# A change to a kernel

A Trainium2 kernel in raw Bass. Each change is traced through the code before it is run; then its result is given, and at the end why.

## The inputs

From the reference program:

~~~python
kernel_name = 'mk_audio_tower_d1_tok_audfeat512_r4_6cce78'
~~~

The reference program's inputs, by name, type and shape:

~~~text
x: float32 [64, 750, 128]
L0_tok_W: float32 [128, 2048]
L0_tok_b: float32 [128]
L0_attn_gamma: float32 [128]
L0_attn_beta: float32 [128]
L0_attn_wq1: float32 [512, 128]
L0_attn_wqd: float32 [512, 3]
L0_attn_wk1: float32 [512, 128]
L0_attn_wkd: float32 [512, 3]
L0_attn_wv1: float32 [512, 128]
L0_attn_wvd: float32 [512, 3]
L0_attn_wout: float32 [128, 512]
L0_ffn_gate_weight: float32 [16, 128]
L0_ffn_w1: float32 [16, 512, 128]
L0_ffn_w2: float32 [16, 128, 512]
~~~

## The kernel

This version passes the check below. Parts that the changes do not touch are left out, as marked.

~~~python
from contextlib import ExitStack
import concourse.bass as bass
from concourse import mybir
F32 = mybir.dt.float32
F32R = mybir.dt.float32r
BF16 = mybir.dt.bfloat16
I32 = mybir.dt.int32
U32 = mybir.dt.uint32
ALU = mybir.AluOpType
ACT = mybir.ActivationFunctionType
AXX = mybir.AxisListType.X
B, T, D = 64, 750, 128
P, S = 16, 8
NT = 93
MR = NT + 1
H, DH = 8, 64
E, F = 16, 512
EPS = 1e-5
GB = 4
# ... lines 20 to 23 left out
GT = GB * NT
QB = H * DH // 128
NBLK = 3 * QB
# ... lines 27 to 35 left out
ESTRIDE = 32
C_IOTA, C_BASE, C_TILE, C_BLK, C_REP, C_END = 0, E, 2 * E, 2 * E + 1, 2 * E + 1 + GB, 2 * E + 1 + GB + 128
def build(nc, x, w_tok, b_tok, gamma, beta, wq, wk, wv, cq, ck, cv, w_out, w_gate, w1, w2,
# ... lines 39 to 41 left out
    with ctx:
        def sb(name, shape, dt=F32):
            return ctx.enter_context(nc.sbuf_tensor(name, shape, dt))
        def sem(name):
            return ctx.enter_context(nc.semaphore(name))
# ... lines 47 to 49 left out
        taps = sb("taps", [D, NBLK, 3])
        wout = sb("wout", [128, QB, D])
        wgate = sb("wgate", [D, E])
        w1s = sb("w1s", [D, E * F])
        ident = sb("ident", [128, 128])
        bias = sb("bias", [NT, 2, GT], BF16)
        ident16 = sb("ident16", [128, 128], BF16)
# ... lines 57 to 61 left out
        tokT = sb("tokT", [D, GT])
        resid = sb("resid", [NT, B * D])
# ... lines 64 to 69 left out
        xn = sb("xn", [NT, GB, D])
        xnT = sb("xnT", [D, GT])
        qkv = [sb(f"qkv{u}", [128, NBLK, GB, NT]) for u in range(2)]
        early = qkv[1][:].rearrange("p k b n -> p (k b n)")
        bias32, tri32 = early[:NT, 0:2 * GT], early[:NT, 2 * GT:2 * GT + NT]
# ... lines 75 to 86 stand in the diff
        veps2 = sb("veps2", [NT, GB])
        rstd2 = sb("rstd2", [NT, GB])
        nmean2 = sb("nmean2", [NT, GB])
        shift2 = sb("shift2", [NT, GB])
        hn = [sb(f"hn{u}", [NT, GB, D]) for u in range(2)]
        hnT = sb("hnT", [D, GT])
# ... lines 93 to 108 left out
        rw = sb("rw", [NT, GB, ESTRIDE])
# ... lines 110 to 122 left out
        OUT_ROWS = ((0, 80), (80, NT))
        AHEAD = 3
        late = [qkv[u][:].rearrange("p k b n -> p (k b n)") for u in range(2)]
# ... lines 126 to 135 left out
        with ExitStack() as phase1:
            def split_sb(name, shape):
                return tuple(phase1.enter_context(nc.sbuf_tensor(f"{name}_{part}", shape, F32R)) for part in ("hi", "lo"))
# ... lines 139 to 141 left out
            wqkv_hi, wqkv_lo = split_sb("wqkv", [D, NBLK, 128])
            xnT_hi, xnT_lo = zip(*(split_sb(f"xnT{u}", [D, GT]) for u in range(2)))
# ... lines 144 to 149 left out
        tab = spare[0:1, 500:500 + 2 * 128].bitcast(I32)
        ntl, mine, tend, past, pastt, invc = (spare[:, 400 + k * E:400 + (k + 1) * E] for k in range(6))
        psTP = ctx.enter_context(nc.psum_tensor("psTP", [128, 4, 512], F32))
        psSO = ctx.enter_context(nc.psum_tensor("psSO", [128, 4, 512], F32))
        psTok, psP, psV = psTP[:, 0, :], [psTP[:, 1, :], psTP[:, 2, :]], psTP[:, 3, :]
# ... lines 155 to 162 stand in the diff
        psOut = [psX4[:NT, :, :] for psX4 in psMix]
        psX = [psS[:, 0, :], psS[:, 1, :], psV, psTok]
        psUp = [psO[:, 0, :], psO[:, 1, :], psP[0], psP[1]]
        x_in = [sem(f"x_in{u}") for u in range(2)]
        small_in, attn_w_in, proj_w_in, expert_w_in, zero_tile_out = (
            sem("small_in"), sem("attn_w_in"), sem("proj_w_in"), sem("expert_w_in"), sem("zero_tile_out"))
        tok_w_in = [sem(f"tok_w_in{s}") for s in range(GB)]
        late_w_in = sem("late_w_in")
# ... lines 171 to 179 stand in the diff
            sem("ln_stat"), sem("ln_mv"), sem("ln_veps"), sem("ln_nmean"), sem("ln_rstd"), sem("ln_shift"), sem("xn_ready"))
        xnT_tr, xnT_evac, xnT_hi_done, xnT_lo_done = (
# ... lines 182 to 192 stand in the diff
        hnT_tr, hnT_evac, gate_mm, logit_copy, top_done, topi_done, idxf_done = (
            sem("hnT_tr"), sem("hnT_evac"), sem("gate_mm"), sem("logit_copy"), sem("top_done"),
            sem("topi_done"), sem("idxf_done"))
        hot_done, mask_done, gap_done, egap_done, wden_done, w0_done, w1_done = (
            sem("hot_done"), sem("mask_done"), sem("gap_done"), sem("egap_done"), sem("wden_done"),
            sem("w0_done"), sem("w1_done"))
        rank_mm, pos_done, base_done, sel_done, slotf_done, slot_done, wsel_done, rw_done = (
            sem("rank_mm"), sem("pos_done"), sem("base_done"), sem("sel_done"), sem("slotf_done"), sem("slot_done"),
            sem("wsel_done"), sem("rw_done"))
        rwT_tr, rwT_evac = sem("rwT_tr"), sem("rwT_evac")
        scattered = [sem(f"scattered{u}") for u in range(2)]
        dve_step, tcol_ready, table_mm, table_ready, tail_ready, tails_out = (
            sem("dve_step"), sem("tcol_ready"), sem("table_mm"), sem("table_ready"), sem("tail_ready"), sem("tails_out"))
        early_step, early_tcol, early_mm, early_table = (
            sem("early_step"), sem("early_tcol"), sem("early_mm"), sem("early_table"))
        xs_in = [sem(f"xs_in{k}") for k in range(NR)]
        xs_early = [sem(f"xs_early{k}") for k in range(NRE)]
        xs_tr, xs_evac, up_mm, silu_done, sum_mm = (
            sem("xs_tr"), sem("xs_evac"), sem("up_mm"), sem("silu_done"), sem("sum_mm"))
        w_dve_ready, w_act_ready, tile_sum, part_tr, part_evac, mean_ready, down_mm, y_evac, y_rep, ymix_ready = (
            sem("w_dve_ready"), sem("w_act_ready"), sem("tile_sum"), sem("part_tr"), sem("part_evac"), sem("mean_ready"),
            sem("down_mm"), sem("y_evac"), sem("y_rep"), sem("ymix_ready"))
        mean_zero, mix_mm, out_add = sem("mean_zero"), sem("mix_mm"), sem("out_add")
        out_done = [sem(f"out_done{p}") for p in range(2)]
        iota = misc[:NT, C_IOTA:C_IOTA + E]
        def heads(psum, width):
            return psum[:NT, :, 0:4 * width].rearrange("p a (h c) -> p a h c", c=width)
        def wait(eng, s, value):
            if isinstance(value, int) and value <= 0:
                return
            eng.wait_ge(s, value)
        passed = sem("passed")
        def wait_apart(eng, s, value):
            wait(eng, s, value)
            if not isinstance(value, int):
                eng.sem_inc(passed, 1)
        class Stage:
            def more(self, t, s):
                return not isinstance(t, int) or t * GB + s + 1 < NPIECE
# ... lines 232 to 247 left out
        def fetch_tiles(eng, first):
            eng.wait_ge(table_ready, 1)
            for u in range(2):
                eng.wait_ge(scattered[u], 16 * B)
# ... lines 252 to 299 left out
        def store(eng, part):
            lo, hi = OUT_ROWS[part]
# ... lines 302 to 309 left out
        def _(sp):
            def load(q, u):
                sp.dma_start(x_raw[u][:, :], x[:, bass.ds(q * PIECE, PIECE)]).then_inc(x_in[u], 16)
# ... lines 313 to 327 left out
            for dst, src in ((bias32[:, :], c_bias), (tri32[:, :], c_tri), (wout[:, :, :], w_out), (wgate[:, :], w_gate)):
                sp.dma_start(dst, src).then_inc(attn_w_in, 16)
# ... lines 330 to 335 left out
            sp.wait_ge(zeros_ready, 1)
            sp.dma_start(rows[E * CAP:ROWS, :], zeros[:, :]).then_inc(zero_tile_out, 16)
            fetch_early(sp, 0, NRE)
            sp.wait_ge(proj_mm, NG * NBLK)
# ... lines 340 to 347 left out
        def _(pe):
# ... lines 349 to 352 left out
            def tok_taps(t, s, first, count):
                if first == 0:
                    pe.wait_ge(x_lo_done, t * GB + (s + 1))
                    if isinstance(t, int) and t == 0:
                        pe.wait_ge(wtok_lo_done, s + 1)
                        pe.wait_ge(pads_ready, 4)
                    if s == 0:
                        wait(pe, tok_evac, t)
                for j in range(first, first + count):
                    at = (j // 2) * GM + j % 2
                    mm = split_product(psTok[:, 0:GM], wtok_hi[:, s, j, :], wtok_lo[:, s, j, :],
                                       x_hi[s % 2][:, at:at + GM], x_lo[s % 2][:, at:at + GM],
                                       start=(s == 0 and j == 0), stop=(s == GB - 1 and j == 3))
                if first + count == 4:
                    mm.then_inc(tap_mm, 1)
            def proj(t, u, f, k):
                if k == 0:
                    wait(pe, xnT_lo_done, t - 1)
                    if isinstance(t, int) and t == 2:
                        pe.wait_ge(wqkv_lo_done, 1)
                        pe.wait_ge(proj_w_in, 16 * 6)
                if k == 1 and f.norm:
                    wait(pe, res_evac, t)
                if k == 10 and f.norm:
                    wait(pe, xnT_evac, t)
                wait(pe, conv_done, (t - 2) * NBLK + (k - 1))
                split_product(psP[(k + 1) % 2][:, 0:GT], wqkv_hi[:, k, :], wqkv_lo[:, k, :], xnT_hi[u][:, :], xnT_lo[u][:, :],
                              start=True, stop=True).then_inc(proj_mm, 1)
# ... lines 381 to 393 left out
            def turn_quad(q):
                wait(pe, xs_evac, QUAD * q)
                for c in range(QUAD):
                    i = q * QUAD + c
                    pe.wait_ge(xs_early[i % NRE], 16 * (i // NRE + 1))
                    nc.tensor.transpose(psTok[:, c * 128:(c + 1) * 128], xsE[i % NRE][:, :], ident[:, :]).then_inc(xs_tr, 1)
            def up_quad(q, first, count):
                for c in range(first, first + count):
                    i = q * QUAD + c
                    weights_ready_early(i)
                    pe.wait_ge(xs_evac, QUAD * (q + 1))
                    wait(pe, silu_done, i - 1)
                    if i < 2:
                        pe.wait_ge(conv_done, NG * NBLK)
                    for j in range(FB):
# ... lines 409 to 447 stand in the diff
                            pe.wait_ge(small_in, 16 * 5)
                        wait(pe, conv_done, (t - 2) * NBLK)
                        for b in range(GB):
                            mm = nc.tensor.transpose(psP[0][:NT, b * D:(b + 1) * D], tokT[:, b * NT:(b + 1) * NT],
                                                     ident[:, :])
                        mm.then_inc(tok_tr, 1)
                    if f.tok:
# ... lines 455 to 516 stand in the diff
                            mm = nc.tensor.matmul(psGate[:, b * E:(b + 1) * E], hnT[:, b * NT:(b + 1) * NT],
                                                  wgate[:, :], start=True, stop=True)
                        mm.then_inc(gate_mm, 1)
                        if q is not None:
# ... lines 521 to 526 stand in the diff
                            nc.tensor.matmul(psRank[:, (b + 1) * E:].rearrange("p (b e) -> p b e", e=E), ones16[:, :NT], later,
                                             start=False, stop=(b == GB - 2))
                        for b in range(GB):
                            mm = nc.tensor.matmul(psTot, ones16[:, :], mask[:, b * E:(b + 1) * E],
                                                  start=(b == 0), stop=(b == GB - 1))
                        mm.then_inc(rank_mm, 1)
                        if q is not None:
                            up_quad(q - 1, 2, 2)
                            turn_quad(q)
                    if f.tok:
                        tok_taps(t, s, 3, 1)
                    if f.proj:
# ... lines 539 to 546 stand in the diff
                        mm.then_inc(out_mm, 1)
                    if q is not None and s == 0:
                        up_quad(q, 0, QUAD)
                    if isinstance(t, int) and t == NG and s == 1:
                        pe.wait_ge(early_tcol, 1)
                        for c in range(2):
                            mm = nc.tensor.matmul(psTok[0:1, c * 128:(c + 1) * 128], tcol_e[:, c:c + 1], ident[:, :],
# ... lines 554 to 558 left out
            pe.wait_ge(rwT_evac, NG)
            for c in range(2):
                mm = nc.tensor.matmul(psV[0:1, c * 128:(c + 1) * 128], tcol[:, c:c + 1], ident[:, :],
                                      start=True, stop=True)
            mm.then_inc(table_mm, 1)
            def turn(r, k):
# ... lines 565 to 567 left out
                nc.tensor.transpose(psX[k % NX][:, 0:128], xs[k % NR][:, :], ident[:, :]).then_inc(xs_tr, 1)
# ... lines 569 to 614 left out
            nc.tensor.matmul(psV[:, 128:256], misc[:, C_REP:C_REP + 128], ysb[:, :], start=True,
# ... lines 616 to 626 left out
        def _(ac):
            for s in range(GB):
                ac.dma_start(wtok_raw[:, s, :, :], w_tok[:, s, :, :]).then_inc(tok_w_in[s], 16)
            def high(q, u):
                wait(ac, tap_mm, q - 1)
                nc.scalar.activation(x_hi[u][:, 0:PIECE], x_raw[u][:, :], ACT.Copy).then_inc(x_hi_done, 1)
            def tap2(t, u, k):
                wait(ac, proj_mm, (t - 2) * NBLK + (k + 1))
                if k == 0 and isinstance(t, int) and t == 2:
                    ac.wait_ge(taps_ready, 1)
                    ac.wait_ge(wqkv_lo_done, 1)
                nc.scalar.activation(qkv[u][:, k, :, :], psP[(k + 1) % 2][:, 0:GT].rearrange("p (b n) -> p b n", n=NT),
                                     ACT.Copy, scale=taps[:, k, 2:3]).then_inc(tap2_done, 1)
            ac.wait_ge(x_in[0], 16)
            high(0, 0)
            for s in range(GB):
                ac.wait_ge(tok_w_in[s], 16)
                nc.scalar.activation(wtok_hi[:, s, :, :], wtok_raw[:, s, :, :], ACT.Copy).then_inc(wtok_hi_done, 1)
            def normalise(g, rstd, shift, dst, s_shift, s_done):
                wait_apart(ac, s_shift, g + 1)
                for b in range(GB):
# ... lines 648 to 653 stand in the diff
                nc.scalar.activation(xsQ[q % 2][:, :], psTok[:, :], ACT.Copy).then_inc(xs_evac, QUAD)
            def silu_quad(q, first, count):
                for c in range(first, first + count):
                    i = q * QUAD + c
# ... lines 658 to 660 left out
                    if copies_early(i + NX) if i + NX < EARLY else copies(i + NX):
                        expert(ac, lambda d, w: nc.scalar.activation(d, w, ACT.Copy), i + NX, i + NX, w_act_ready)
            def step(t, u, f):
                for s in range(GB):
# ... lines 665 to 695 stand in the diff
                        nc.scalar.activation(xnT[:, :], psP[1][:, 0:GT], ACT.Identity, bias=bet[:, 0:1],
# ... lines 697 to 705 stand in the diff
                        wait(ac, scattered[u], (t - u - 4) * (16 * GB))
                        normalise(t - 4, rstd2, shift2, hn[u], ln2_shift, hn_ready)
# ... lines 708 to 722 stand in the diff
                    if isinstance(t, int) and t == NG + 2 and s == 3:
                        ac.wait_ge(early_table, 1)
                        ac.wait_ge(expert_w_in, 16 * 2 * GB)
                        ac.wait_ge(v_tr, (NG - 1) * GB)
                        ac.wait_ge(s_mm, (NG - 1) * GB)
                        for k in range(NX):
                            if copies_early(k):
                                expert(ac, lambda d, w: nc.scalar.activation(d, w, ACT.Copy), k, k, w_act_ready)
                    if f.gate and s == 3:
                        wait(ac, gap_done, t - 3)
                        nc.scalar.activation(egap[:, :], gap[:, :], ACT.Exp).then_inc(egap_done, 1)
                    if q == 2:
                        silu_quad(q - 1, 0, QUAD)
                        quad_copy(q)
                    if f.proj:
                        tap2(t, u, 3 * s + 2)
                    if isinstance(t, int) and t == 1 and s == 1:
                        ac.wait_ge(proj_w_in, 16 * 6)
                        nc.scalar.activation(wqkv_hi[:, :, :], wqkv_raw[:, :, :], ACT.Copy).then_inc(wqkv_hi_done, 1)
                    if isinstance(t, int) and t == 0 and s == GB - 1:
                        ac.wait_ge(small_in, 16 * 5)
                    if f.tok and s == GB - 1:
                        wait(ac, tap_mm, t * GB + GB)
                        wait(ac, tok_tr, t)
                        nc.scalar.activation(tokT[:, :].rearrange("p (b n) -> p b n", n=NT),
                                             psTok[:, 0:GM].rearrange("p (b n) -> p b n", n=MR)[:, :, 0:NT], ACT.Identity,
                                             bias=btok[:, 0:1]).then_inc(tok_evac, 1)
# ... lines 750 to 755 left out
            def xs_copy(i, k):
                ac.wait_ge(xs_tr, i + 1)
                wait(ac, up_mm, i - (NX - 1))
                nc.scalar.activation(xsT[k][:, :], psX[k][:, 0:128], ACT.Copy).then_inc(xs_evac, 1)
            def tile(r, k):
# ... lines 761 to 764 left out
                if exists(i + NX) and copies(k + NX):
                    expert(ac, lambda d, w: nc.scalar.activation(d, w, ACT.Copy), i + NX, k + NX, w_act_ready)
            for q in LAST_QUADS:
                if q == LAST_QUADS[0]:
                    quad_copy(q)
# ... lines 770 to 772 left out
                if q + 1 in LAST_QUADS:
                    quad_copy(q + 1)
# ... lines 775 to 777 left out
            silu_quad(LAST_QUADS[-1], 2, 1)
            xs_copy(EARLY + 2, 2)
            silu_quad(LAST_QUADS[-1], 3, 1)
            run_tiles(ac, tile)
# ... lines 782 to 789 stand in the diff
            for buf in x_hi + x_lo:
                nc.vector.tensor_copy(buf[:, PIECE:PIECE + 2], zeros[:, 0:2]).then_inc(pads_ready, 1)
            for s in range(GB):
                dve.wait_ge(wtok_hi_done, s + 1)
                nc.vector.tensor_tensor(wtok_lo[:, s, :, :], wtok_raw[:, s, :, :], wtok_hi[:, s, :, :].bitcast(F32),
                                        ALU.subtract).then_inc(wtok_lo_done, 1)
            dve.wait_ge(small_in, 16 * 5)
            nc.vector.tensor_copy(base[0][:, :], misc[:, C_BASE:C_BASE + E]).then_inc(consts_ready, 1)
            dve.wait_ge(rwzero_ready, 1)
            dve.wait_ge(consts_ready, 1)
            def conv(t, u, k):
                src = psP[(k + 1) % 2][:, 0:GT].rearrange("p (b n) -> p b n", n=NT)
                dst = qkv[u][:, k, :, :]
                wait(dve, tap2_done, (t - 2) * NBLK + (k + 1))
                nc.vector.scalar_tensor_tensor(dst[:, :, 1:NT], src[:, :, 0:NT - 1], taps[:, k, 1:2], dst[:, :, 1:NT],
                                               ALU.mult, ALU.add).then_inc(tap1_done, 1)
                wait(dve, tap1_done, (t - 2) * NBLK + (k + 1))
                nc.vector.scalar_tensor_tensor(dst[:, :, 2:NT], src[:, :, 0:NT - 2], taps[:, k, 0:1], dst[:, :, 2:NT],
                                               ALU.mult, ALU.add).then_inc(conv_done, 1)
# ... lines 809 to 821 left out
            def early_piece(s):
                tile_no = misc[:, C_TILE:C_TILE + 1]
                if s == 0:
                    dve.wait_ge(base_done, FULL_AFTER)
# ... lines 826 to 836 left out
                if s == 2:
# ... lines 838 to 842 left out
                    nc.vector.tensor_scalar(tcol_e[:, 1:2], tcol_e[:, 3:4], float(F), None, ALU.mult).then_inc(early_tcol, 1)
                if s == 3:
                    early_link(nc.vector.tensor_scalar(tcol_e[:, 5:6], tile_no, float(EARLY), None, ALU.is_lt))
                    early_link(nc.vector.tensor_tensor(tcol_e[:, 5:6], tcol_e[:, 5:6], tcol_e[:, 3:4], ALU.mult))
                    early_link(nc.vector.tensor_tensor(used_e[:, :], tend_e[:, :], fl_e[:, :], ALU.subtract))
                    early_link(nc.vector.tensor_scalar(used_e[:, :], used_e[:, :], float(EARLY), None, ALU.min))
                    early_link(nc.vector.tensor_scalar(tend_e[:, :], tend_e[:, :], float(EARLY), None, ALU.min))
                    early_link(nc.vector.tensor_tensor(used_e[:, :], tend_e[:, :], used_e[:, :], ALU.subtract))
            def tile_total(i, src):
                wait_apart(dve, silu_done, i + 1)
                nc.vector.tensor_reduce(part[:, bass.ds(i, 1), :].rearrange("p i j -> p (i j)"),
                                        src[:, :].rearrange("p (j n) -> p j n", n=128), AXX, ALU.add)\
                    .then_inc(tile_sum, 1)
            def first_weights():
                dve.wait_ge(expert_w_in, 16 * 2 * GB)
                dve.wait_ge(v_tr, (NG - 1) * GB)
# ... lines 859 to 867 left out
            def step(t, u, f):
                for s in range(GB):
                    n = (t - 3) * GB + s
                    prev = f.attn and s > 0 or f.last and s == 0
                    q = quad(t, s)
                    if f.scat and s == 0:
                        place(t - 5, 1 - u)
                    if f.gate and s == 1:
                        wait(dve, res_add, (t - 3) * GB)
                        stats(t - 4, stat2, mv2, ln2_stat, ln2_mv)
                        if not f.attn:
                            sum_quad(0)
                    if f.gate and s == 3:
                        choose(t - 4)
                    if f.norm and s == 2:
                        wait(dve, res_evac, t)
# ... lines 884 to 915 stand in the diff
                        conv(t, u, 3 * s + 1)
                    if f.proj:
                        conv(t, u, 3 * s + 2)
                    if isinstance(t, int) and t == NG + 2 and s == 3:
                        first_weights()
                    if prev:
                        dve.wait_ge(out_mm, n)
                        res = resid[:, bass.ds((n - 1) * D, D)]
                        nc.vector.tensor_tensor(res, psWout, res, ALU.add).then_inc(res_add, 1)
                    if f.gate and s == 2:
                        route(t - 4)
                    if isinstance(t, int) and t == NG + 3 and s == 0:
                        nc.vector.memset(mean[:, :, :], 0.0).then_inc(mean_zero, 1)
                    if isinstance(t, int) and t == NG - 1:
                        early_piece(s)
                    if isinstance(t, int) and t == NG and s == 2:
                        dve.wait_ge(early_mm, 1)
                        nc.vector.tensor_copy(tab_e[:, :], psTok[0:1, 0:2 * 128]).then_inc(early_table, 1)
            def route(g):
                wait(dve, gate_mm, g + 1)
                nc.vector.tensor_copy(logit[:, :, :].rearrange("p b e -> p (b e)"), psGate).then_inc(logit_copy, 1)
                wait_apart(dve, logit_copy, g + 1)
# ... lines 938 to 944 left out
                nc.vector.tensor_tensor(gap[:, :], top[:, :, 1], top[:, :, 0], ALU.subtract).then_inc(gap_done, 1)
            def choose(g):
# ... lines 947 to 949 left out
                nc.vector.tensor_tensor(hot[:, :, :], iota.unsqueeze(1).broadcast_to([NT, 2 * GB, E]),
                                        idxf[:, :, :].rearrange("p k b -> p (k b)").unsqueeze(2)
                                        .broadcast_to([NT, 2 * GB, E]), ALU.is_equal).then_inc(hot_done, 1)
# ... lines 953 to 955 left out
            def rank(g, u):
                wait(dve, rank_mm, g + 1)
                was = base[u]
                nc.vector.tensor_tensor(pos[:, :].rearrange("p (b e) -> p b e", e=E),
                                        psRank.rearrange("p (b e) -> p b e", e=E),
                                        was[:NT, :].unsqueeze(1).broadcast_to([NT, GB, E]), ALU.add)\
                    .then_inc(pos_done, 1)
                nc.vector.tensor_tensor(base[1 - u][:, :], was[:, :], psTot, ALU.add).then_inc(base_done, 1)
            def place(g, u):
# ... lines 965 to 967 left out
                nc.vector.reciprocal(wts[:, 0, :], wden[:, :]).then_inc(w0_done, 1)
                wait(dve, pos_done, g + 1)
# ... lines 970 to 974 left out
                nc.vector.tensor_tensor(wts[:, 1, :], egap[:, :], wts[:, 0, :], ALU.mult).then_inc(w1_done, 1)
                wait(dve, sel_done, g + 1)
                nc.vector.tensor_reduce(slotf[:, :], sel[:, :, :], AXX, ALU.add).then_inc(slotf_done, 1)
                wait(dve, w1_done, g + 1)
                nc.vector.tensor_tensor(wsel[:, :, :], hot[:, :, :],
                                        wts[:, :, :].rearrange("p k b -> p (k b)").unsqueeze(2)
                                        .broadcast_to([NT, 2 * GB, E]), ALU.mult).then_inc(wsel_done, 1)
# ... lines 982 to 984 left out
                wait(dve, rwT_evac, g)
                nc.vector.tensor_tensor(rw[:, :, 0:E], wsel[:, 0:GB, :], wsel[:, GB:, :], ALU.add).then_inc(rw_done, 1)
                wait(dve, base_done, g + 1)
# ... lines 988 to 1022 left out
            nc.vector.tensor_copy(tab[:, :], psV[0:1, 0:2 * 128]).then_inc(table_ready, 1)
# ... lines 1024 to 1042 left out
            nc.vector.tensor_copy(ymix[:, :], psV[:, 128:256]).then_inc(ymix_ready, 1)
# ... lines 1044 to 1049 left out
        def _(pool):
# ... lines 1051 to 1054 left out
            def constants():
                pool.wait_ge(small_in, 16 * 5)
                pool.wait_ge(attn_w_in, 16 * 4)
                nc.gpsimd.tensor_copy(bias[:, :, :].rearrange("p a n -> p (a n)"), bias32[:, :]).then_inc(bias_cast, 1)
                nc.gpsimd.tensor_copy(ident16[:, :], ident[:, :]).then_inc(bias_cast, 1)
                nc.gpsimd.tensor_copy(tri[:, :], tri32[:, :]).then_inc(bias_cast, 1)
                nc.gpsimd.memset(ones16[:, :], 1.0).then_inc(bias_cast, 1)
# ... lines 1062 to 1064 left out
            def step(t, u, f):
                for s in range(GB):
# ... lines 1067 to 1070 left out
                    if f.norm and s == 2:
# ... lines 1072 to 1080 left out
                        nc.gpsimd.tensor_tensor(shift[:, :], nmean[:, :], rstd[:, :], ALU.mult).then_inc(ln_shift, 1)
                    if f.gate and s == 1:
# ... lines 1083 to 1091 left out
                        nc.gpsimd.tensor_tensor(shift2[:, :], nmean2[:, :], rstd2[:, :], ALU.mult).then_inc(ln2_shift, 1)
                    if f.tok and f.more(t, s):
                        low(t * GB + (s + 1), (s + 1) % 2)
                    if isinstance(t, int) and t == 2 and s == 0:
                        constants()
                    if isinstance(t, int) and 4 <= t <= 5:
# ... lines 1098 to 1100 left out
                    if f.norm and s == 3:
                        wait(pool, xnT_hi_done, t)
                        nc.gpsimd.tensor_tensor(xnT_lo[1 - u][:, :], xnT[:, :], xnT_hi[1 - u][:, :].bitcast(F32), ALU.subtract)\
                            .then_inc(xnT_lo_done, 1)
                    if f.scat and f.attn:
                        scatter(t - 5, u, 2 * s, 2)
                    if f.scat and f.gate and not f.attn and s == 1:
# ... lines 1108 to 1118 left out
def kernel(**inputs):
    import numpy as np
    import concourse.bacc as bacc
    from concourse.bass_utils import run_bass_kernel_spmd
    x = np.asarray(inputs["x"])
    padded = np.zeros((B, MR * S, D), x.dtype)
    padded[:, :T] = x
    def w(name):
        return np.asarray(inputs[name])
    def blocks(a):
        return a.T.reshape(D, QB, 128)
# ... lines 1130 to 1136 stand in the diff
    misc[:, C_TILE] = np.arange(128)
    misc[:, C_BLK:C_BLK + GB] = np.arange(128)[:, None] // ESTRIDE == np.arange(GB)
    misc[:, C_REP:C_REP + 128] = np.arange(128)[None, :] % ESTRIDE == np.arange(128)[:, None] % ESTRIDE
    data = {
        "x": padded.reshape(NG, GB, MR, S, D).transpose(4, 0, 3, 1, 2).reshape(D, B * S * MR),
# ... lines 1142 to 1147 left out
        "w_out": w("L0_attn_wout").T.reshape(QB, 128, D).transpose(1, 0, 2),
# ... lines 1149 to 1151 left out
        "c_ident": np.eye(128, dtype=np.float32),
        "c_bias": alibi.reshape(NT, 2 * GT).astype(np.float32),
        "c_tri": (i < j).astype(np.float32),
# ... lines 1155 to 1158 left out
    for name, a in data.items():
        a = np.ascontiguousarray(a)
        arrays[f"in_{name}"] = a
        args.append(nc.dram_tensor(f"in_{name}", a.shape, mybir.dt.from_np(a.dtype), kind="ExternalInput").ap())
    args.append(nc.dram_tensor("out_0", (B, NT, D), F32, kind="ExternalOutput").ap())
# ... lines 1164 to 1166 left out
~~~

## The check

Each version is built for the chip and then run in the instruction-level simulator with its race detector on. The run must end, and the outputs must be finite and agree with the reference within bounds. A version can fail by a data race, a semaphore race, a deadlock, NaN or inf, wrong values, a read of memory that it has not written, or a refusal by the build. The simulator fills memory that was never written with NaN and refuses most reads of bytes that still belong to an earlier tile.

## Change 1, to the kernel above

~~~diff
--- before.py
+++ after.py
@@ -75,12 +75,11 @@
         early0 = qkv[0][:].rearrange("p k b n -> p (k b n)")
         wtok_raw = early0[:, 0:P * D].rearrange("p (s j e) -> p s j e", s=GB, j=4)
         wqkv_raw = early0[:, P * D:P * D + NBLK * 128].rearrange("p (k c) -> p k c", c=128)
-        vrow = [sb(f"vrow{u}", [NT, H, DH + 1]) for u in range(2)]
-        rmax = sb("rmax", [NT, 2, 4])
-        shifted = sb("shifted", [NT, 2, 4, NT])
+        vrow = [sb(f"vrow{u}", [NT, H, DH]) for u in range(2)]
+        rmin = sb("rmin", [NT, 2, 4])
+        prob = sb("prob", [NT, 2, 4, NT])
         probT = sb("probT", [NT, 2, 4, NT])
         rden = sb("rden", [NT, 2, 4])
-        attn = sb("attn", [NT, H * DH])
         attnT = sb("attnT", [128, QB, NT])
         stat2 = sb("stat2", [NT, GB, 6])
         mv2 = sb("mv2", [NT, GB, 2])
@@ -155,8 +154,9 @@
         psS, psO = psSO[:, 0:2, :], psSO[:, 2:4, :]
         psMix = [psTP, psSO]
         psWout = psO[:NT, 0, 384:512]
-        psTot = psO[:, 0, 264:264 + E]
+        psTot = psO[:, 1, 0:E]
         psRT = psV[:, 384:384 + NT]
+        psPT = [psO[:NT, 0, 0:GT], psV[:NT, 0:GT]]
         psHn = psO[:, 1, 0:GT]
         psGate = psO[:NT, 1, 384:448]
         psRank = psO[:NT, 1, 448:512]
@@ -171,9 +171,8 @@
         wtok_hi_done, wtok_lo_done, wqkv_hi_done, wqkv_lo_done, pads_ready = (
             sem("wtok_hi_done"), sem("wtok_lo_done"), sem("wqkv_hi_done"), sem("wqkv_lo_done"), sem("pads_ready"))
         half_ready = sem("half_ready")
-        consts_ready, zeros_ready, taps_ready, bias_cast, vones_ready, rwzero_ready = (
-            sem("consts_ready"), sem("zeros_ready"), sem("taps_ready"), sem("bias_cast"),
-            sem("vones_ready"), sem("rwzero_ready"))
+        consts_ready, zeros_ready, taps_ready, bias_cast, rwzero_ready = (
+            sem("consts_ready"), sem("zeros_ready"), sem("taps_ready"), sem("bias_cast"), sem("rwzero_ready"))
         x_hi_done, x_lo_done = sem("x_hi_done"), sem("x_lo_done")
         tap_mm, tok_evac, tok_tr, res_evac = sem("tap_mm"), sem("tok_evac"), sem("tok_tr"), sem("res_evac")
         ln_stat, ln_mv, ln_veps, ln_nmean, ln_rstd, ln_shift, xn_ready = (
@@ -182,11 +181,11 @@
             sem("xnT_tr"), sem("xnT_evac"), sem("xnT_hi_done"), sem("xnT_lo_done"))
         proj_mm, tap2_done, tap1_done, conv_done = (
             sem("proj_mm"), sem("tap2_done"), sem("tap1_done"), sem("conv_done"))
-        v_tr, v_evac, s_mm, max_done, shift_done = (
-            sem("v_tr"), sem("v_evac"), sem("s_mm"), sem("max_done"), sem("shift_done"))
-        p_tr, p_evac, pv_mm, den_done, norm_done = (
-            sem("p_tr"), sem("p_evac"), sem("pv_mm"), sem("den_done"), sem("norm_done"))
-        a_tr, a_evac, out_mm, res_add = sem("a_tr"), sem("a_evac"), sem("out_mm"), sem("res_add")
+        v_tr, v_evac, s_mm, min_done, exp_done = (
+            sem("v_tr"), sem("v_evac"), sem("s_mm"), sem("min_done"), sem("exp_done"))
+        rden_done, prob_ready, p_tr, p_evac, pv_mm = (
+            sem("rden_done"), sem("prob_ready"), sem("p_tr"), sem("p_evac"), sem("pv_mm"))
+        a_evac, out_mm, res_add = sem("a_evac"), sem("out_mm"), sem("res_add")
         ln2_stat, ln2_mv, ln2_veps, ln2_nmean, ln2_rstd, ln2_shift, hn_ready = (
             sem("ln2_stat"), sem("ln2_mv"), sem("ln2_veps"), sem("ln2_nmean"), sem("ln2_rstd"), sem("ln2_shift"),
             sem("hn_ready"))
@@ -409,39 +408,70 @@
                         mm = nc.tensor.matmul(psP[i % 2][:, j * 128:(j + 1) * 128], wtile[i % NX][:, j * 128:(j + 1) * 128],
                                               xsQ[q % 2][:, c * 128:(c + 1) * 128], start=True, stop=True)
                     mm.then_inc(up_mm, 1)
+            def scores(t, u, s, n):
+                if s == 0:
+                    wait(pe, conv_done, (t - 3) * NBLK + 2 * QB)
+                    if isinstance(t, int) and t == 3:
+                        pe.wait_ge(bias_cast, 4)
+                        pe.wait_ge(attn_w_in, 16 * 4)
+                wait(pe, exp_done, n * 2)
+                for a in range(2):
+                    nc.tensor.matmul(psS[:NT, a, 0:4 * NT], ident16[:NT, :NT], bias[:, a, :],
+                                     start=True, stop=False, skip_group_check=True)
+                for hh in range(4):
+                    for a in range(2):
+                        lo = 64 * a
+                        mm = nc.tensor.matmul(psS[:NT, a, hh * NT:(hh + 1) * NT],
+                                              qkv[1 - u][lo:lo + 64, hh, s, :], qkv[1 - u][lo:lo + 64, QB + hh, s, :],
+                                              start=False, stop=True, skip_group_check=True)
+                mm.then_inc(s_mm, 1)
+            def turn_prob(n):
+                pe.wait_ge(prob_ready, n)
+                wait(pe, a_evac, n - 1)
+                pe.wait_ge(v_evac, n)
+                for a in range(2):
+                    for hh in range(4):
+                        mm = nc.tensor.transpose(psPT[a][:, hh * NT:(hh + 1) * NT], prob[:, a, hh, :], ident[:NT, :NT])
+                    mm.then_inc(p_tr, 1)
+            def turn_values(t, u, f, s, n):
+                if s == 0:
+                    pe.wait_ge(conv_done, (t - 2) * NBLK)
+                wait(pe, p_evac, n * 2)
+                if f.scat and s == 1:
+                    wait(pe, rwT_evac, t - 4)
+                for j in range(QB):
+                    mm = nc.tensor.transpose(psV[:NT, j * 128:(j + 1) * 128],
+                                             qkv[1 - u][:, 2 * QB + j, s, :], ident[:, :])
+                mm.then_inc(v_tr, 1)
+            def weigh(s, n):
+                pe.wait_ge(p_evac, n * 2)
+                pe.wait_ge(v_evac, n)
+                for hh in range(4):
+                    for a in range(2):
+                        mm = nc.tensor.matmul(psO[64 * a:64 * a + 64, 0, hh * NT:(hh + 1) * NT],
+                                              vrow[(s + 1) % 2][:, 2 * hh + a, :], probT[:, a, hh, :],
+                                              start=True, stop=True)
+                mm.then_inc(pv_mm, 1)
             def step(t, u, f):
                 for s in range(GB):
                     n = (t - 3) * GB + s
                     prev = f.attn and s > 0 or f.last and s == 0
                     q = quad(t, s)
+                    if f.attn:
+                        scores(t, u, s, n)
+                    if f.proj:
+                        proj(t, u, f, 3 * s)
                     if prev:
-                        pe.wait_ge(shift_done, n)
-                        for a in range(2):
-                            for hh in range(4):
-                                mm = nc.tensor.transpose(psS[:NT, a, hh * NT:(hh + 1) * NT], shifted[:, a, hh, :],
-                                                         ident[:NT, :NT])
-                            mm.then_inc(p_tr, 1)
+                        turn_prob(n)
                     if f.gate and s == 2:
                         wait(pe, hn_ready, t - 3)
-                        wait(pe, norm_done, n - 1 if f.attn else B)
+                        wait(pe, base_done, t - 4)
                         for b in range(GB):
                             mm = nc.tensor.transpose(psHn[:, b * NT:(b + 1) * NT], hn[u][:, b, :],
                                                      ident[:NT, :NT])
                         mm.then_inc(hnT_tr, 1)
                     if q is not None and s == 2:
                         turn_quad(q)
-                    if f.proj and s == 0:
-                        proj(t, u, f, 3 * s)
-                    if f.attn:
-                        if s == 0:
-                            pe.wait_ge(conv_done, (t - 2) * NBLK)
-                        wait(pe, a_evac, n - 1)
-                        for j in range(QB):
-                            mm = nc.tensor.transpose(psV[:NT, j * 128:(j + 1) * 128],
-                                                     qkv[1 - u][:, 2 * QB + j, s, :], ident[:, :])
-                        mm.then_inc(v_tr, 1)
-                    if f.proj and s > 0:
-                        proj(t, u, f, 3 * s)
                     if f.norm and s == 0:
                         wait(pe, tok_evac, t)
                         if isinstance(t, int) and t == 1:
@@ -455,62 +485,27 @@
                         tok_taps(t, s, 0, 1)
                     if q is not None and s == 0:
                         turn_quad(q)
-                    if prev:
-                        pe.wait_ge(p_evac, n * 2)
-                        pe.wait_ge(v_evac, n)
-                        wait(pe, norm_done, n - 1)
-                        wait(pe, res_add, n - 1)
-                        if f.gate and s == 2:
-                            wait(pe, hnT_evac, t - 3)
-                        if f.gate and s == 3:
-                            wait(pe, logit_copy, t - 3)
-                        if f.scat and s == 0:
-                            wait(pe, pos_done, t - 4)
-                        for h in range(H):
-                            mm = nc.tensor.matmul(psO[:NT, h // 4, (h % 4) * (DH + 1):(h % 4 + 1) * (DH + 1)],
-                                                  probT[:, h % 2, h // 2, :], vrow[(s + 1) % 2][:, h, :],
-                                                  start=True, stop=True)
-                        mm.then_inc(pv_mm, 1)
+                    if f.attn:
+                        turn_values(t, u, f, s, n)
                     if f.norm and s == 3:
                         wait(pe, xn_ready, t)
                         wait(pe, conv_done, (t - 2) * NBLK + 9)
                         for b in range(GB):
                             mm = nc.tensor.transpose(psP[1][:, b * NT:(b + 1) * NT], xn[:, b, :], ident[:NT, :NT])
                         mm.then_inc(xnT_tr, 1)
-                    if f.attn:
-                        if s == 0 and isinstance(t, int) and t == 3:
-                            pe.wait_ge(bias_cast, 4)
-                            pe.wait_ge(attn_w_in, 16 * 4)
-                        wait(pe, p_evac, n * 2)
-                        for a in range(2):
-                            nc.tensor.matmul(psS[:NT, a, 0:4 * NT], ident16[:NT, :NT], bias[:, a, :],
-                                             start=True, stop=False, skip_group_check=True)
-                        for hh in range(4):
-                            for a in range(2):
-                                lo = 64 * a
-                                mm = nc.tensor.matmul(psS[:NT, a, hh * NT:(hh + 1) * NT],
-                                                      qkv[1 - u][lo:lo + 64, hh, s, :], qkv[1 - u][lo:lo + 64, QB + hh, s, :],
-                                                      start=False, stop=True, skip_group_check=True)
-                        mm.then_inc(s_mm, 1)
+                    if f.tok:
+                        tok_taps(t, s, 1, 1)
+                    if prev:
+                        weigh(s, n)
                     if f.proj:
                         proj(t, u, f, 3 * s + 1)
                     if f.tok:
-                        tok_taps(t, s, 1, 2)
-                    if f.attn and prev:
-                        pe.wait_ge(v_evac, n + 1)
+                        tok_taps(t, s, 2, 1)
                     if f.scat and s == 0:
                         wait(pe, rw_done, t - 4)
-                        wait(pe, a_evac, n - 1 if prev else B)
-                        mm = nc.tensor.transpose(psRT, rw[:, :, :].rearrange("p b e -> p (b e)"),
-                                                 ident[:NT, :NT])
-                        if not prev:
-                            mm.then_inc(rwT_tr, 1)
-                    if prev:
-                        pe.wait_ge(norm_done, n)
-                        for j in range(QB):
-                            mm = nc.tensor.transpose(psV[:, j * NT:(j + 1) * NT], attn[:, j * 128:(j + 1) * 128],
-                                                     ident[:NT, :NT])
-                        mm.then_inc(a_tr, 1)
+                        wait(pe, v_evac, n + 1 if f.attn else B)
+                        nc.tensor.transpose(psRT, rw[:, :, :].rearrange("p b e -> p (b e)"),
+                                            ident[:NT, :NT]).then_inc(rwT_tr, 1)
                     if f.gate and s == 2:
                         wait(pe, hnT_evac, t - 3)
                         for b in range(GB):
@@ -521,6 +516,7 @@
                             up_quad(q, 0, 2)
                     if f.gate and s == 3:
                         wait(pe, mask_done, t - 3)
+                        wait(pe, pos_done, t - 4)
                         nc.tensor.matmul(psRank[:, :], tri[:, :], mask[:, :], start=True, stop=False)
                         for b in range(GB - 1):
                             later = mask[:, b * E:(b + 1) * E].unsqueeze(1).broadcast_to([NT, GB - 1 - b, E])
@@ -539,8 +535,7 @@
                         proj(t, u, f, 3 * s + 2)
                     if prev:
                         pe.wait_ge(a_evac, n)
-                        if f.gate and s == 3:
-                            wait(pe, base_done, t - 3)
+                        wait(pe, res_add, n - 1)
                         for j in range(QB):
                             mm = nc.tensor.matmul(psWout, attnT[:, j, :], wout[:, j, :],
                                                   start=(j == 0), stop=(j == QB - 1))
@@ -648,6 +643,12 @@
                     i = nc.scalar.activation(dst[:, b, :], resid[:, bass.ds(g * (GB * D) + b * D, D)], ACT.Identity,
                                              bias=shift[:, b:b + 1], scale=rstd[:, b:b + 1])
                 i.then_inc(s_done, 1)
+            def exponentials(a):
+                for hh in range(4):
+                    i = nc.scalar.activation(prob[:, a, hh, :], psS[:NT, a, hh * NT:(hh + 1) * NT], ACT.Exp,
+                                             bias=rmin[:, a, hh:hh + 1], scale=-1.0,
+                                             accum_out=psS[:NT, a, 4 * NT + hh:4 * NT + hh + 1])
+                i.then_inc(exp_done, 1)
             def quad_copy(q):
                 ac.wait_ge(xs_tr, QUAD * (q + 1))
                 wait(ac, up_mm, QUAD * (q - 1))
@@ -665,31 +666,34 @@
                     n = (t - 3) * GB + s
                     prev = f.attn and s > 0 or f.last and s == 0
                     q = quad(t, s)
-                    if prev:
-                        wait(ac, pv_mm, n - 1)
-                        for a in range(2):
-                            ac.wait_ge(p_tr, n * 2 - 1 + a)
-                            nc.scalar.activation(probT[:, a, :, :].rearrange("p h n -> p (h n)"),
-                                                 psS[:NT, a, 0:4 * NT], ACT.Exp).then_inc(p_evac, 1)
-                    if f.gate and s == 2:
-                        wait(ac, hnT_tr, t - 3)
-                        nc.scalar.activation(hnT[:, :], psHn, ACT.Copy).then_inc(hnT_evac, 1)
-                    if f.attn:
-                        ac.wait_ge(v_tr, n + 1)
-                        wait(ac, pv_mm, n - 1)
-                        if isinstance(t, int) and t == 3 and s == 0:
-                            ac.wait_ge(vones_ready, 2)
-                        nc.scalar.activation(vrow[s % 2][:, :, 0:DH],
-                                             psV[:NT, :].rearrange("p (h d) -> p h d", d=DH), ACT.Copy)\
-                            .then_inc(v_evac, 1)
-                    if q == 0 or q == 1:
-                        quad_copy(q)
                     if f.proj:
                         tap2(t, u, 3 * s)
                     if f.norm and s == 0:
                         wait(ac, tok_tr, t)
                         nc.scalar.activation(resid[:, bass.ds((t - 1) * (GB * D), GB * D)], psP[0][:NT, :],
                                              ACT.Copy).then_inc(res_evac, 1)
+                    if f.tok and f.more(t, s):
+                        ac.wait_ge(x_in[(s + 1) % 2], t * (16 * GB // 2) + (16 * ((s + 1) // 2) + 16))
+                        high(t * GB + (s + 1), (s + 1) % 2)
+                    if prev:
+                        wait(ac, pv_mm, n - 1)
+                        for a in range(2):
+                            ac.wait_ge(p_tr, n * 2 - 1 + a)
+                            nc.scalar.activation(probT[:, a, :, :].rearrange("p h n -> p (h n)"), psPT[a],
+                                                 ACT.Copy).then_inc(p_evac, 1)
+                    if f.gate and s == 2:
+                        wait(ac, hnT_tr, t - 3)
+                        nc.scalar.activation(hnT[:, :], psHn, ACT.Copy).then_inc(hnT_evac, 1)
+                    if f.attn:
+                        ac.wait_ge(min_done, n + 1)
+                        wait(ac, p_tr, n * 2)
+                        exponentials(0)
+                        ac.wait_ge(v_tr, n + 1)
+                        wait(ac, pv_mm, n - 1)
+                        nc.scalar.activation(vrow[s % 2][:, :, :].rearrange("p h d -> p (h d)"), psV[:NT, :], ACT.Copy)\
+                            .then_inc(v_evac, 1)
+                    if q == 0 or q == 1:
+                        quad_copy(q)
                     if f.norm and s == 3:
                         wait(ac, xnT_tr, t)
                         wait(ac, xnT_lo_done, t - 1)
@@ -697,9 +701,8 @@
                                              scale=gam[:, 0:1]).then_inc(xnT_evac, 1)
                         wait(ac, xnT_evac, t)
                         nc.scalar.activation(xnT_hi[1 - u][:, :], xnT[:, :], ACT.Copy).then_inc(xnT_hi_done, 1)
-                    if f.tok and f.more(t, s):
-                        ac.wait_ge(x_in[(s + 1) % 2], t * (16 * GB // 2) + (16 * ((s + 1) // 2) + 16))
-                        high(t * GB + (s + 1), (s + 1) % 2)
+                    if f.attn:
+                        exponentials(1)
                     if f.norm and s == 2:
                         normalise(t - 1, rstd, shift, xn, ln_shift, xn_ready)
                     if f.gate and s == 1:
@@ -708,15 +711,12 @@
                     if f.proj:
                         tap2(t, u, 3 * s + 1)
                     if f.scat and s == 0:
-                        if prev:
-                            ac.wait_ge(a_tr, n)
-                        else:
-                            ac.wait_ge(rwT_tr, 1)
+                        wait(ac, rwT_tr, t - 4)
                         nc.scalar.activation(rwT[:, bass.ds((t - 5) * NT, NT)], psRT, ACT.Copy).then_inc(rwT_evac, 1)
                     if prev:
-                        ac.wait_ge(a_tr, n)
+                        ac.wait_ge(pv_mm, n)
                         wait(ac, out_mm, n - 1)
-                        nc.scalar.activation(attnT[:, :, :].rearrange("p j n -> p (j n)"), psV[:, 0:GT],
+                        nc.scalar.activation(attnT[:, :, :].rearrange("p j n -> p (j n)"), psO[:, 0, 0:GT],
                                              ACT.Copy).then_inc(a_evac, 1)
                     if q == 0:
                         silu_quad(q, 0, QUAD)
@@ -782,8 +782,6 @@
             store(ac, 1)
         @block.vector
         def _(dve):
-            for u in range(2):
-                nc.vector.memset(vrow[u][:, :, DH:DH + 1], 1.0).then_inc(vones_ready, 1)
             nc.vector.memset(zeros[:, :], 0.0).then_inc(zeros_ready, 1)
             nc.vector.memset(rw[:, :, :], 0.0).then_inc(rwzero_ready, 1)
             dve.wait_ge(zeros_ready, 1)
@@ -884,32 +882,24 @@
                         stats(t - 1, stat, mv, ln_stat, ln_mv)
                     if isinstance(t, int) and t == 1 and s == 2:
                         dve.wait_ge(proj_w_in, 16 * 6)
-                        nc.vector.tensor_scalar(taps[:, 0:QB, :], taps[:, 0:QB, :], float(DH) ** -0.5, None,
+                        nc.vector.tensor_scalar(taps[:, 0:QB, :], taps[:, 0:QB, :], -float(DH) ** -0.5, None,
                                                 ALU.mult).then_inc(taps_ready, 1)
                         dve.wait_ge(wqkv_hi_done, 1)
                         nc.vector.tensor_tensor(wqkv_lo[:, :, :], wqkv_raw[:, :, :], wqkv_hi[:, :, :].bitcast(F32),
                                                 ALU.subtract).then_inc(wqkv_lo_done, 1)
                         dve.wait_ge(taps_ready, 1)
+                    if f.attn:
+                        dve.wait_ge(s_mm, n + 1)
+                        nc.vector.tensor_reduce(rmin[:, :, :], heads(psS, NT), AXX, ALU.min).then_inc(min_done, 1)
                     if f.proj:
                         conv(t, u, 3 * s)
-                    if prev:
-                        o = heads(psO, DH + 1)
-                        dve.wait_ge(pv_mm, n)
-                        nc.vector.reciprocal(rden[:, :, :], o[:, :, :, DH]).then_inc(den_done, 1)
-                        dve.wait_ge(den_done, n)
-                        wait(dve, a_tr, n - 1)
-                        nc.vector.tensor_tensor(attn[:, :].rearrange("p (a h d) -> p a h d", a=2, d=DH),
-                                                o[:, :, :, 0:DH],
-                                                rden[:, :, :].unsqueeze(3).broadcast_to([NT, 2, 4, DH]),
-                                                ALU.mult).then_inc(norm_done, 1)
                     if f.attn:
-                        dve.wait_ge(s_mm, n + 1)
-                        nc.vector.tensor_reduce(rmax[:, :, :], heads(psS, NT), AXX, ALU.max).then_inc(max_done, 1)
-                        dve.wait_ge(max_done, n + 1)
-                        wait(dve, p_tr, n * 2)
-                        nc.vector.tensor_tensor(shifted[:, :, :, :], heads(psS, NT),
-                                                rmax[:, :, :].unsqueeze(3).broadcast_to([NT, 2, 4, NT]),
-                                                ALU.subtract).then_inc(shift_done, 1)
+                        dve.wait_ge(exp_done, n * 2 + 2)
+                        nc.vector.reciprocal(rden[:, :, :], psS[:NT, :, 4 * NT:4 * NT + 4]).then_inc(rden_done, 1)
+                        dve.wait_ge(rden_done, n + 1)
+                        nc.vector.tensor_tensor(prob[:, :, :, :], prob[:, :, :, :],
+                                                rden[:, :, :].unsqueeze(3).broadcast_to([NT, 2, 4, NT]),
+                                                ALU.mult).then_inc(prob_ready, 1)
                     if f.gate and s == 3:
                         rank(t - 4, u)
                     if f.proj:
@@ -1130,7 +1120,7 @@
     def tapcols(a):
         return a.reshape(QB, 128, 3).transpose(1, 0, 2)
     i, j = np.arange(NT)[:, None], np.arange(NT)[None, :]
-    alibi = np.stack([np.where(j <= i, (j - i) * 0.5 ** (h + 1), -1e30) for a in range(2) for h in range(a, H, 2)], 1)
+    alibi = np.stack([np.where(j <= i, (i - j) * 0.5 ** (h + 1), 1e30) for a in range(2) for h in range(a, H, 2)], 1)
     misc = np.zeros((128, C_END), np.float32)
     misc[:, C_IOTA:C_IOTA + E] = np.arange(E)
     misc[:, C_BASE:C_BASE + E] = np.arange(E) * CAP
~~~

### Trace

1. Hunks in order.
- SBUF: `vrow` loses its ones column; `rmin`, `prob` replace `rmax`, `shifted`; `attn` goes.
- PSUM: `psTot` moves to `psO[:,1,0:16]`; new `psPT` = psO0 and psV, columns 0:372 (GT = 4·93).
- Semaphores: `vones_ready`, `max_done`, `shift_done`, `den_done`, `norm_done`, `a_tr` go; `min_done`, `exp_done`, `rden_done`, `prob_ready` come.
- PE: new `scores`, `turn_prob`, `turn_values`, `weigh`; step reordered; `psHn`, `psRT`, `psRank`, `psWout` get new waits.
- ACT: `exponentials` with `accum_out` in psS; probT copied from `psPT`; attnT from psO0.
- DVE: negated taps, min reduce, reciprocal, in-place scaling of `prob`.
- Host: alibi negated, mask +1e30.

2. Banks. psTP: 0 psTok, 1–2 psP, 3 psV. psSO: 0–1 psS, 2 psO0, 3 psO1. psO0 holds psPT[0], the `weigh` output and psWout (384:512). psO1 holds psHn, psTot, psGate, psRank. NG = 64/4 = 16. Per n: `exp_done` +2, `p_tr` +2, `p_evac` +2, the others +1. The Trainium skill, "PSUM — Partial Sum Buffer", states that two engines on one bank × quadrant collide even at disjoint columns, and that ScalarE and VectorE queues are strict FIFO while matmuls complete in program order; the same-engine read-after-write still needs a semaphore.

3. Values. psS = −(qk·scale + old alibi); masked entries +1e30. Exp(−psS + rmin) = exp(s − max), masked entries exp(−1e30) = 0. `-float(DH) ** -0.5` is −0.125. The diagonal is unmasked, so the sum is at least 1. `weigh`: lhsT [93,64], rhs probT [93 keys, 93 queries], output partition 64a, block hh = head 2hh+a, features (2hh+a)·64+d = hh·128+64a+d, matching `wout` block j. The alibi order `for a ... for h in range(a,H,2)` agrees with the scores. `accum_out` covers columns 372:376, fp32, written by ACT before `exp_done`. Whether the builder accepts a PSUM accumulator output the Trainium skill does not say; ScalarE 4-byte PSUM writes are legal.

4. psS. Does `scores(n)` collide with readers of step n−1? It waits `exp_done >= 2n`. The readers in step n−1 are the min reduce (before the exps, via `min_done`), the exps, and a third:
`dve.wait_ge(exp_done, n * 2 + 2)` then `nc.vector.reciprocal(rden, psS[:NT, :, 4*NT:4*NT+4])`.
Run n=0 to n=1 (t=3, s=0 to s=1). ACT's `exponentials(1)` brings `exp_done` to 2. DVE is released to read psS banks 0–1, columns 372:376. PE's `scores(1)` has `wait(pe, exp_done, 2)`, the same event, and writes psS banks 0–1, columns 0:372, partitions 0–92. Same banks, same quadrants, disjoint columns.

5. Does an earlier PE wait already cover reciprocal(n−1)? PE waits in step n−1, middle trip: `prob_ready >= n-1` covers reciprocal(n−2) only. `proj(3s+2)` waits `conv_done >= (t-2)·12 + 3s+1`, meaning conv k=0..3s of this t plus... counted: conv k raises the count to base+k+1, so base+3s+1 is conv(3s). On DVE conv(3s) precedes the reciprocal. So no cover. `wait(pe, res_add, n-1)` in step n−1 is `res_add >= n-2`, issued on DVE in step n−2. `a_evac`, `p_evac`, `v_evac` come from ACT; attnT copy waits `pv_mm`, `out_mm`; tap2(3s+1) on ACT waits only `proj_mm`. At s=0, `scores` waits `conv_done >= (t-3)·12+8`, convs of the previous t up to k=7, which sit in s=2, not s=3. At n=0→1: after `scores(0)` PE runs proj(0), tok_tr, turn_values(0), proj(1), proj(2) with `conv_done >= 12+1`, and reaches `scores(1)` with nothing from after reciprocal(0). `rden_done` is waited on only by DVE; `prob_ready >= n` comes in `turn_prob(n)`, which stands after `scores(n)`. The PE write into psS banks and the DVE read of those banks are unordered from n=1 on, through the last trip n=63. No byte overlaps: `start=True` clears bits, not data, so the sums survive; the fault is a bank conflict.

6. rmin. DVE min(n) rewrites `rmin`; exps(n−1) read it. DVE waited `exp_done >= 2n` in step n−1: ordered. ACT reads after `min_done >= n+1`.

7. prob. exps(n) write after `p_tr >= 2n` (transposes of prob n−1, which followed `prob_ready >= n`). DVE scales after `exp_done` and `rden_done`. The next exps writing 372:376 follow `p_tr >= 2n`, hence reciprocal(n−1). That chain holds for ACT, unlike for PE.

8. psO0. `turn_prob(n)` waits `a_evac >= n-1` (attnT copy out of psO0). But DVE's `res_add` read of psWout from step n−1 (after `out_mm >= n-1`, raising `res_add` to n−1) is in the same bank. `turn_prob(n)` waits `prob_ready >= n`, issued in step n−1 before that res_add. `proj(3s)` in step n waits `conv_done >= base+3s-1`, conv(3s−2), also before res_add. So the psPT[0] transposes against the psWout read of step n−1 are a second unordered bank pair, first at n=2. `weigh(n)` follows `p_evac >= 2n`. The out matmul waits `a_evac >= n` and `res_add >= n-1`: ordered.

9. psV. `turn_prob` waits `v_evac >= n`; `turn_values` waits `p_evac >= 2n`; psRT waits `v_evac >= n+1`. The rwT copy at s=0 against `turn_prob` at s=1 writing psV 0:372: `a_evac >= n-1` follows the rwT copy in ACT order, and `turn_values` waits `rwT_evac`. In-order completion covers it.

10. psO1. psHn waits `base_done >= t-4` (last psTot and psRank readers); psGate follows `hnT_evac`; rank waits `mask_done`, downstream of `logit_copy`, and `pos_done`. psTot's `start=True` follows the finished rank group, so the cleared bits do no harm.

11. Deadlock. Step n: scores needs exps(n−1), done in ACT step n−1. ACT: tap2(3s) needs proj(3s), probT copies need `turn_prob`, exps need min(n), which DVE issues after `s_mm` and before conv(3s). `turn_values` needs `p_evac`, which precedes exps. DVE's reciprocal waits `exponentials(1)`; before it ACT at s=3 needs `xnT_tr`, which PE issues after `conv_done >= base+9` (conv 8, step s=2): available. At s=2 DVE's `stats` precede min and need earlier items only. `rwT_tr` now counts once per t, reaching t−4. No cycle found. Removed `vones_ready` has no remaining waiter in the printed lines.

12. Weighing. Values, shapes and counts agree; no cycle. The first fault is the psS pair of step 5: PE's `scores(1)` and DVE's reciprocal(0) are released by the same `exp_done` count and touch the same banks and quadrants with no ordering on any schedule. Second is psO0 in step 8. Both are at disjoint columns, so they show only as bank conflicts; a byte-level detector would let the version pass. The forecast is a data race of the PSUM bank kind.

Verdict before the run: it fails with a data race (chance of passing: 30 in 100).

### Result

The version failed with a data race.

~~~text
PsumBankConflict: PSUM bank conflict (core 0): PE WRITE(psSO) and the earlier DVE READ(psSO) both use PSUM bank 4, partitions 0-31, and nothing orders them: the earlier instruction is DVE instruction #57 and engine PE is only synchronized with DVE instructions through #56.
Prior Instruction I-8031 : DVE Reciprocal wait:S[exp_done]>=2 out=[dt.float32@rden_set:[[8, 93], [1, 8]]] in=[dt.float32@psSO_set+372:[[2048, 93], [512, 2], [1, 4]]]  update:S[rden_done]++1
Current Instruction I-1315 :  PE Matmult wait:S[exp_done]>=2 out=[dt.float32@psSO_set:[[2048, 93], [1, 372]]] in=[dt.bfloat16@bias_set:[[744, 93], [1, 372]], dt.bfloat16@ident16_set:[[128, 93], [1, 93]]] start_tensor_calc=True stop_tensor_calc=False tile_size=(128, 128) tile_position=(0, 0) 
~~~

## Trying a fix

Steps 4 and 5 found it: DVE #57 is `reciprocal(rden...)` for n=0, the bias matmul opens `scores(1)`, and both wait `exp_done>=2` on bank 4. A repair can order PE behind `rden_done`. Step 8 names the same slip on psO0, where `turn_prob` needs `res_add` too.

~~~diff
--- before.py
+++ after.py
@@ -416,4 +416,5 @@
                         pe.wait_ge(attn_w_in, 16 * 4)
                 wait(pe, exp_done, n * 2)
+                wait(pe, rden_done, n)
                 for a in range(2):
                     nc.tensor.matmul(psS[:NT, a, 0:4 * NT], ident16[:NT, :NT], bias[:, a, :],
@@ -429,4 +430,5 @@
                 pe.wait_ge(prob_ready, n)
                 wait(pe, a_evac, n - 1)
+                wait(pe, res_add, n - 1)
                 pe.wait_ge(v_evac, n)
                 for a in range(2):
~~~

`rden_done >= n` means reciprocal(n-1) has read psS before `scores(n)` writes; `res_add >= n-1` means psWout was read before `turn_prob(n)` writes psO0. Both counts come from DVE's previous step, whose PE inputs, `out_mm >= n-1` included, are issued before PE's step n, so no cycle appears. The remaining risk is a fault the early stop hid: the accumulator output into PSUM, or a pair that rests on left-out lines. Chance of passing: 77 in 100.

The patched version passed the check.

The run confirms that with both waits no reported race remains and no deadlock arises; no run tested the `res_add` hunk alone, and the patched version was not run on a chip. The patch cures the fault. It gives up the overlap of `scores(n)` with reciprocal n−1 and of `turn_prob(n)` with the `psWout` read of step n−1, as the shared banks require. The kept `exp_done` wait in `scores` and `res_add` wait before the out matmul are now redundant.

## Why change 1 failed

The rule comes from the Trainium skill, "PSUM — Partial Sum Buffer": two engines in one bank × quadrant collide even at disjoint columns. Before the change, DVE's last psS read raised `shift_done`, which PE awaited before its transposes, and `res_add` was awaited before the weighing matmuls.

A chip would be harmed where the two accesses overlap: the skill page gives status 1004 and mostly wrong data for the colliding reader, here the one that fills `rden`.

The trace in hindsight. Steps 4 and 5 decided the case and hold.

Settled: the builder accepts `accum_out` in PSUM (step 3), and between two engines in PSUM the detector works per bank and quadrant, even at disjoint columns (step 12). Step 8's fault stands by the code, not run alone; the patched version does not have it. Step 8 is incomplete on `weigh(n)`: `p_evac >= 2n` orders it against ACT's copies only, so by the printed lines its writes to psO0 are also unordered against DVE's `psWout` read of step n−1. The `res_add` wait in `turn_prob`, which stands before `weigh`, closes that pair too.

Step 9's "In-order completion covers it" rests on ScalarE's strict FIFO queue: the `a_evac` count that `turn_prob` awaits is raised by an ACT instruction that stands behind the rwT copy. The patched version still rests on that order between the rwT copy and `turn_prob`, and the check accepts it. Left-out lines carried step 5's "through the last trip n=63", step 10's `mask_done` chain, and step 11's `stats` and `rwT_tr` counts.

To carry over. When a change adds a new reader or a new tenant to a PSUM bank, even in spare columns, list every engine that touches that bank in the same quadrants. Check that each access is ordered after the earlier accesses by other engines, through their own increments or through increments ordered after them. A wait for the same count that releases the other access orders nothing between the two.
